# A change to a kernel

A Trainium2 kernel in raw Bass. Each change is traced through the code before it is run; then its result is given, and at the end why.

## The inputs

The reference program's inputs, by name, type and shape:

~~~text
x: float32 [16, 256, 256]
ctx_1024: float32 [16, 256, 256]
g_xattn: float32 [1]
g_ffn: float32 [1]
L0_xattn_W_kv: float32 [512, 256]
L0_xattn_b_kv: float32 [512]
L0_xattn_W_out: float32 [256, 256]
L0_xattn_b_out: float32 [256]
L0_ffn_gate_w: float32 [8, 256]
L0_ffn_w1: float32 [8, 256, 1024]
L0_ffn_w2: float32 [8, 1024, 256]
~~~

## The kernel

This version passes the check below. Parts that the changes do not touch are left out, as marked.

~~~python
from contextlib import ExitStack
import concourse.bass as bass
from concourse import mybir
def flamingo_gated_block_kernel(nc, x, ctx_in, g_xattn, g_ffn, W_kv, b_kv, W_out, b_out, gate_w, w1, w2, out):
    fp32 = mybir.dt.float32
    bf16 = mybir.dt.bfloat16
    f32r = mybir.dt.float32r
    u32 = mybir.dt.uint32
    ALU = mybir.AluOpType
    ACT = mybir.ActivationFunctionType
    AX = mybir.AxisListType
    B, T, D = x.shape
    E, _, F = w1.shape
    P = 128
    H = 16
    DK = D // H
    CAP = 2 * T // E
    G = 4
    BG = B // G
    J = T // P
    TG = BG * J
    DC = D // P
    FC = F // P
    PR = BG // 2
    EARLY, LATE, ROUTING = (11, 11), (12, 13), (4, 12)
    HV, HP = max(LATE), H - min(ROUTING)
    EPS = 1e-5
    Q = 4
    FQ = F // Q
    NT = G * TG
    NE = G * E
    LAG = 3
    XB = 6
    N0 = E + LAG
    R0 = BG * E
    R2 = J * R0
    n1 = NT - N0 + 1
    gl = G - 1
    routing = lambda s: s % TG == 2 and s > TG
    heads = lambda t: ROUTING if routing(t) else LATE if t >= N0 - 1 else EARLY
    assert 2 * CAP == P and TG == E and BG == 4 and n1 == NE - E - 2
    x_t = x.rearrange("b (j p) c -> (b j) p c", p=P)
    c_t = ctx_in.rearrange("b (j p) c -> (b j) p c", p=P)
# ... lines 44 to 47 left out
    w1x_d = nc.dram_tensor("w1_parts", [E * Q, P, 2, DC, FQ], fp32).ap()
    xn_d = [nc.dram_tensor(f"xn_scratch{g}", [TG * P, D], fp32).ap() for g in range(G)]
    es = ExitStack()
    with es:
        def sb(name, shape, dt=fp32):
            return es.enter_context(nc.sbuf_tensor(name, shape, dt))
        def sb_overlaid(first, second):
            with nc.sbuf_tensor(*first) as one:
                pass
            return one, sb(*second)
        def sem(name):
            return es.enter_context(nc.semaphore(name))
        def sems(name, k):
            return [sem(f"{name}{i}") for i in range(k)]
        ident = sb("ident", [P, P])
        minus_ident = sb("minus_ident", [P, P], f32r)
        ones_b = sb("ones_b", [3, P], bf16)
        neg_half = sb("neg_half", [P, 2])
# ... lines 66 to 72 left out
        xt = sb("xt", [P, XB, D])
# ... lines 74 to 86 left out
        S = sb("S", [P, H * DK])
        Sc = sb("Sc", [P, H * DK])
# ... lines 89 to 93 left out
        x2 = sb("x2", [P, 2, D])
        x_junk = sb("x_junk", [P, D])
        x_sum = sb("x_sum", [P, 1])
        x_mean = sb("x_mean", [P, 2])
        x_square = sb("x_square", [P, 1])
        x_shift = sb("x_shift", [P, 1])
        eps = sb("eps", [P, 1])
# ... lines 101 to 103 left out
        x2_mean = sb("x2_mean", [P, 2])
        x2_shift = sb("x2_shift", [P, 1])
        ve = sb("ve", [P, 2])
        rs = sb("rs", [P, 2])
        xn = sb("xn", [P, 2, D])
        xnT = sb("xnT", [P, DC, P])
        lg = sb("lg", [P, J, BG, E])
# ... lines 111 to 129 left out
        w1in, w1s = sb_overlaid(("w1in", [P, Q, 2, DC, FQ], fp32), ("w1s", [P, Q, 2, DC, FQ], f32r))
        w2l, w2s = sb_overlaid(("w2l", [P, 2, FC, D], f32r), ("w2s", [P, 2, FC, D], fp32))
        w1raw = sb("w1raw", [P, 2, Q, DC, FQ])
        w2h = sb("w2h", [P, FC, D], f32r)
        hp0 = sb("hp0", [P, FC, BG * CAP], f32r)
        hh = [hp0[:, :, :], hp1[:, 0:FC * BG * CAP].rearrange("p (f n) -> p f n", f=FC)]
        ys = sb("ys", [P, 2, PR, D])
        bank = [es.enter_context(nc.psum_tensor(f"bank{i}", [P, 512], fp32)) for i in range(8)]
        KV, S0, S1, HB, YB, XT = bank[0:2], bank[2], bank[3], bank[4:6], bank[6], bank[7]
        LB = HB + [YB, XT]
        rest_loaded = sem("rest_loaded")
        setup_loaded, setup_b, gates_loaded, gates_tanh = sem("setup_loaded"), sem("setup_b"), sem("gates_loaded"), sem("gates_tanh")
        ident_ready, consts_ready, base_ready = sem("ident_ready"), sem("consts_ready"), sem("base_ready")
        setup_t, setup_ev = sem("setup_t"), sem("setup_ev")
        bias_rows, bias_step, bias_moved = sem("bias_rows"), sem("bias_step"), sem("bias_moved")
        grec_ready, eps_ready, ve_set, shift_ready = sem("grec_ready"), sem("eps_ready"), sem("ve_set"), sem("shift_ready")
        shift2_ready = sem("shift2_ready")
        x_loaded, c_loaded = sems("x_loaded", XB), sems("c_loaded", 2)
        ctT_psum, ctT_ready, kv_psum, kvs_ready = sem("ctT_psum"), sem("ctT_ready"), sem("kv_psum"), sem("kvs_ready")
        x_step, vex_ready, x2_step, ve_ready, rs_ready = (
            sem("x_step"), sem("vex_ready"), sem("x2_step"), sem("ve_ready"), sem("rs_ready"))
        q_ready, xn_ready = sem("q_ready"), sem("xn_ready")
        prodv_s, prodp_s, tree_s = sem("prodv_s"), sem("prodp_s"), sem("tree_s")
        Sv_done, Sp_done, mx_done, Sc_ready, E_ready, den_done, rden_done = (
            sem("Sv_done"), sem("Sp_done"), sem("mx_done"), sem("Sc_ready"), sem("E_ready"), sem("den_done"), sem("rden_done"))
        cov_done, cop_done, con_ready = sem("cov_done"), sem("cop_done"), sem("con_ready")
        coT_psum, coT_ready, wo_psum, x2_ready = sem("coT_psum"), sem("coT_ready"), sem("wo_psum"), sem("x2_ready")
# ... lines 157 to 168 left out
        raw_loaded, high_made, low_psum, low_made, parts_stored = (
            [sems("raw_even", Q), sems("raw_odd", Q)], sem("high_made"), sem("low_psum"), sem("low_made"), sems("parts_stored", Q))
# ... lines 171 to 175 left out
        def _(sp):
            def load_x(t):
                if t >= XB:
                    sp.wait_ge(x2_ready, t - XB + 1)
                sp.dma_start(xt[:, t % XB, :], x_t[t]).then_inc(x_loaded[t % XB], 16)
            def load_c(t):
                if t >= 2:
                    sp.wait_ge(ctT_psum, t - 1)
                sp.dma_start(ct[:, t % 2, :], c_t[t]).then_inc(c_loaded[t % 2], 16)
            def store_x2(t):
                sp.wait_ge(x2_ready, t + 1)
                sp.dma_start(o_t[t], x2[:, t % 2, :]).then_inc(x2_stored[t % 2], 16)
            def store_xn(t):
                sp.wait_ge(xn_ready, t + 1)
                sp.dma_start(xn_d[t // TG][P * (t % TG):P * (t % TG) + P, :], xn[:, t % 2, :]).then_inc(xn_stored[t % 2], 16)
            def load_w1(n, k):
                if n > 0:
                    sp.wait_ge(h_psum, Q * (n - 1) + k + 1)
                sp.dma_start(w1in[:, k], w1x_d[Q * (n % E) + k]).then_inc(w1_loaded[k], 16)
            def load_raw(e, k):
                if e > 1:
                    sp.wait_ge(low_psum, Q * (e - 2) + k + 1)
                sp.dma_start(w1raw[:, e % 2, k], w1_q[e, k]).then_inc(raw_loaded[e % 2][k], 16)
            def store_parts(e, k):
                sp.wait_ge(low_made, Q * e + k + 1)
                sp.dma_start(w1x_d[Q * e + k], w1s[:, k].bitcast(fp32)).then_inc(parts_stored[k], 16)
            def load_w2(n):
                if n >= 2:
                    sp.wait_ge(y_psum, 2 * (n - 1))
                sp.dma_start(w2s[:, n % 2, :, :], w2_d[n % E]).then_inc(w2_loaded[n % 2], 16)
# ... lines 206 to 228 left out
            for s in range(NT):
                n = s - N0
                if s + 3 < NT:
                    load_c(s + 3)
                if s == N0 - 1:
                    for k in range(Q):
                        sp.wait_ge(parts_stored[k], 16 * E)
                        load_w1(0, k)
                if 0 <= n and n + 1 < NE:
                    for k in range(2):
                        load_w1(n + 1, k)
                if s + 4 < NT:
                    load_x(s + 4)
                if s < E:
                    for k in range(2):
                        store_parts(s, k)
                        if s + 2 < E:
                            load_raw(s + 2, k)
                if 2 <= s <= NT + 1:
                    store_xn(s - 2)
                if s < E:
                    for k in range(2, Q):
                        store_parts(s, k)
                        if s + 2 < E:
                            load_raw(s + 2, k)
                if 0 <= n and n + 1 < NE:
                    for k in range(2, Q):
                        load_w1(n + 1, k)
# ... lines 257 to 277 left out
        def _(pool):
            def share(heads, in0, in1, dst, n_tree, done, root=None):
                full = [P, heads, DK, DK]
                in0, in1 = in0.unsqueeze(1).broadcast_to(full), in1.unsqueeze(2).broadcast_to(full)
                pv = prod_p[:, 0:heads * DK * DK].rearrange("p (h a b) -> p h a b", a=DK, b=DK)
                pool.tensor_tensor(pv, in0, in1, ALU.mult).then_inc(prodp_s, 1)
                if root is not None:
                    rsqrt(root)
                pool.wait_ge(prodp_s, n_tree + 1)
                src = prod_p[:, 0:heads * DK * DK].rearrange("p (r b) -> p r b", b=DK)
                for k, buf in enumerate((tree_a, tree_b, tree_c)):
                    w = DK >> (k + 1)
                    nxt = buf[:, 0:heads * DK * w].rearrange("p (r b) -> p r b", b=w)
                    pool.tensor_tensor(nxt, src[:, :, 0:w], src[:, :, w:2 * w], ALU.add).then_inc(tree_s, 1)
                    pool.wait_ge(tree_s, 3 * n_tree + k + 1)
                    src = nxt
                pool.tensor_tensor(dst.rearrange("p (r b) -> p r b", b=1), src[:, :, 0:1], src[:, :, 1:2], ALU.add).then_inc(done, 1)
            def rsqrt(n):
                if n < NT:
                    pool.wait_ge(vex_ready, n + 1)
                if n >= 3:
                    pool.wait_ge(ve_ready, n - 2)
                if n >= 1:
                    pool.wait_ge(q_ready, min(n, NT))
                if n >= 4:
                    pool.wait_ge(xn_ready, n - 3)
                pool.tensor_tensor(rs[:, :], ve[:, :], neg_half[:, :], ALU.pow).then_inc(rs_ready, 1)
            def scores(t):
                hk = heads(t)[0]
                qi = q[:, t % 2, :].rearrange("p (h d) -> p h d", d=DK)[:, hk:H, :]
                Kv = kvs[:, t % 2, 0:D].rearrange("p (t d) -> p t d", d=DK)
                pool.wait_ge(q_ready, t + 1)
                pool.wait_ge(kvs_ready, t + 1)
                if t > 0:
                    pool.wait_ge(Sc_ready, t)
                share(H - hk, Kv, qi, S[:, hk * DK:H * DK], 2 * t, Sp_done, t + 1 if routing(t) else None)
            def values(t):
                hc = heads(t)[1]
                Vv = kvs[:, t % 2, D:2 * D].rearrange("p (d t) -> p d t", t=DK)
                Ev = Ex[:, :].rearrange("p (h t) -> p h t", t=DK)[:, hc:H, :]
                pool.wait_ge(E_ready, t + 1)
                if t > 0:
                    pool.wait_ge(con_ready, t)
                share(H - hc, Vv, Ev, co[:, hc * DK:H * DK], 2 * t + 1, cop_done)
            def gather(n):
                g, e = n // E, n % E
                if e == 0:
                    pool.wait_ge(ids_ready, 2 * (g + 1))
                    for stored in xn_stored:
                        pool.wait_ge(stored, 16 * (TG // 2) * (g + 1))
                if n >= 2:
                    pool.wait_ge(xt_psum, n - 1)
                for p in range(PR):
                    pool.indirect_dma_start(out=xg[:, n % 2, p, :], out_offset=None, in_=xn_d[g][:, :],
                                            in_offset=bass.IndirectOffsetOnAxis(ap=ids[:, g % 2, p * E + e:p * E + e + 1], axis=0)
                                            ).then_inc(xg_loaded[n % 2][p], 16)
            def add_rows(n):
                g, e = n // E, n % E
                if e == 0:
                    for stored in x2_stored:
                        pool.wait_ge(stored, 16 * (TG // 2) * (g + 1))
                for p in range(PR):
                    pool.wait_ge(y_ready, 2 * n + p + 1)
                    if n > 0:
                        pool.wait_ge(added[p], 16 * n)
                    pool.indirect_dma_start(out=out_rows[:, :],
                                            out_offset=bass.IndirectOffsetOnAxis(ap=ids[:, g % 2, p * E + e:p * E + e + 1], axis=0),
                                            in_=ys[:, n % 2, p, :], in_offset=None, element_offset=g * TG * P * D,
                                            compute_op=ALU.add).then_inc(added[p], 16)
            def rows_in(s):
                m = s - E - 1
                if m >= 0 and m % E != 0 and m < NE:
                    gather(m)
            def first_rows_in(s):
                m = s - E - 2
                if m >= 0 and m % E == 0 and m < NE:
                    gather(m)
            def rows_out(s):
                if 0 <= s - N0 - 2 < NE:
                    add_rows(s - N0 - 2)
# ... lines 358 to 374 left out
            for s in range(NT):
                scores(s)
                if not routing(s):
                    rsqrt(s + 1)
                rows_out(s)
                first_rows_in(s)
                if not routing(s):
                    rows_in(s)
                values(s)
                if routing(s):
                    rows_in(s)
            rsqrt(NT + 1)
            gather(n1 + 1)
            rsqrt(NT + 2)
            add_rows(n1 - 3)
            add_rows(n1 - 2)
            gather(n1 + 2)
# ... lines 392 to 400 left out
        def _(dve):
            def wait_apart(sem, value):
                dve.wait_ge(sem, value)
                dve.memset(spare[:, :], 0.0)
            def products(heads, in0, in1, dst, n, done):
                full = [P, heads, DK, DK]
                in0, in1 = in0.unsqueeze(1).broadcast_to(full), in1.unsqueeze(2).broadcast_to(full)
                pv = prod_v[:, 0:heads * DK * DK].rearrange("p (h a b) -> p h a b", a=DK, b=DK)
                dve.tensor_tensor(pv, in0, in1, ALU.mult).then_inc(prodv_s, 1)
                dve.wait_ge(prodv_s, n + 1)
                dve.tensor_reduce(dst, prod_v[:, 0:heads * DK * DK].rearrange("p (r b) -> p r b", b=DK), axis=AX.X, op=ALU.add).then_inc(done, 1)
            def residual(t):
                dve.wait_ge(wo_psum, t + 1)
                if t >= 2:
                    dve.wait_ge(x2_stored[t % 2], 16 * (t // 2))
                dve.scalar_tensor_tensor(x2[:, t % 2, :], S0[:, 0:D], tanh_g[:, 0:1], xt[:, t % XB, :],
                                         ALU.mult, ALU.add).then_inc(x2_ready, 1)
            def tile(t):
                hk, hc = heads(t)
                kvp = KV[t % 2]
                row_max, row_rec = kvp[:, 0:H], kvp[:, H:2 * H]
                Kp = kvp[:, 0:D].rearrange("p (t d) -> p t d", d=DK)
                Vp = kvp[:, D:2 * D].rearrange("p (d t) -> p d t", t=DK)
                qi = q[:, t % 2, :].rearrange("p (h d) -> p h d", d=DK)[:, 0:hk, :]
                Ev = Ex[:, :].rearrange("p (h t) -> p h t", t=DK)
                dve.wait_ge(kvs_ready, t + 1)
                dve.wait_ge(q_ready, t + 1)
                products(hk, Kp, qi, S[:, 0:hk * DK], 2 * t, Sv_done)
                if routing(t):
                    choose_tokens(t // TG - 1)
                dve.wait_ge(Sp_done, t + 1)
                dve.wait_ge(Sv_done, t + 1)
                Sv = S[:, :].rearrange("p (h t) -> p h t", t=DK)
                dve.reduce_max(row_max, Sv, AX.X).then_inc(mx_done, 1)
                dve.wait_ge(mx_done, t + 1)
                if t > 0:
                    dve.wait_ge(E_ready, t)
                dve.tensor_tensor(Sc[:, :].rearrange("p (h t) -> p h t", t=DK), Sv,
                                  row_max.unsqueeze(2).broadcast_to([P, H, DK]), ALU.subtract).then_inc(Sc_ready, 1)
                if t > 0:
                    residual(t - 1)
                if routing(t):
# ... lines 443 to 509 left out
            def choose_tokens(g):
                take_probs(g)
                top_rounds(g, range(CAP // 8))
                lists_out(g)
# ... lines 514 to 587 left out
        def _(act):
            def copy(dst, src, done):
                act.activation(dst, src, ACT.Copy).then_inc(done, 1)
            def take_ctT(t):
                act.wait_ge(ctT_psum, t + 1)
                copy(ctT[:, :, :].rearrange("p c t -> p (c t)"), S0[:, 0:D], ctT_ready)
            def take_kv(t):
                act.wait_ge(kv_psum, t + 1)
                if t >= 2:
                    act.wait_ge(cop_done, t - 1)
                copy(kvs[:, t % 2, :], KV[t % 2][:, :], kvs_ready)
            def exponentials(t):
                act.wait_ge(Sc_ready, t + 1)
                if t > 0:
                    act.wait_ge(cov_done, t)
                    act.wait_ge(cop_done, t)
                act.activation(Ex[:, :], Sc[:, :], ACT.Exp, scale=DK ** -0.5).then_inc(E_ready, 1)
            def take_coT(t):
                act.wait_ge(coT_psum, t + 1)
                copy(coT[:, :, :].rearrange("p c t -> p (c t)"), S1[:, 0:D], coT_ready)
            def x_stats(t):
                act.wait_ge(x_loaded[t % XB], 16 * (t // XB) + 16)
                act.activation(x_junk[:, :], xt[:, t % XB, :], ACT.Copy, accum_out=x_sum[:, :]).then_inc(x_step, 1)
                act.wait_ge(x_step, 3 * t + 1)
                act.activation(x_mean[:, t % 2:t % 2 + 1], x_sum[:, :], ACT.Copy, scale=-1.0 / D).then_inc(x_step, 1)
                act.wait_ge(x_step, 3 * t + 2)
                act.activation(x_junk[:, :], xt[:, t % XB, :], ACT.Square, bias=x_mean[:, t % 2:t % 2 + 1],
                               accum_out=x_square[:, :]).then_inc(x_step, 1)
                act.wait_ge(x_step, 3 * t + 3)
                if t > 0:
                    act.wait_ge(rs_ready, t)
                act.activation(ve[:, 0:1], x_square[:, :], ACT.Identity, bias=eps[:, :], scale=1.0 / D).then_inc(vex_ready, 1)
            def x2_stats(t):
                act.wait_ge(x2_ready, t + 1)
                act.activation(x_junk[:, :], x2[:, t % 2, :], ACT.Copy, accum_out=x2_sum[:, :]).then_inc(x2_step, 1)
                act.wait_ge(x2_step, 3 * t + 1)
                act.activation(x2_mean[:, t % 2:t % 2 + 1], x2_sum[:, :], ACT.Copy, scale=-1.0 / D).then_inc(x2_step, 1)
                act.wait_ge(x2_step, 3 * t + 2)
                act.activation(x_junk[:, :], x2[:, t % 2, :], ACT.Square, bias=x2_mean[:, t % 2:t % 2 + 1],
                               accum_out=x2_square[:, :]).then_inc(x2_step, 1)
                act.wait_ge(x2_step, 3 * t + 3)
                act.wait_ge(rs_ready, t + 3)
                act.activation(ve[:, 1:2], x2_square[:, :], ACT.Identity, bias=eps[:, :], scale=1.0 / D).then_inc(ve_ready, 1)
            def make_q(t):
                act.wait_ge(rs_ready, t + 1)
                act.activation(x_shift[:, :], x_mean[:, t % 2:t % 2 + 1], ACT.Copy, scale=rs[:, 0:1]).then_inc(shift_ready, 1)
                act.wait_ge(shift_ready, t + 1)
                if t >= 2:
                    act.wait_ge(Sv_done, t - 1)
                    act.wait_ge(Sp_done, t - 1)
                act.activation(q[:, t % 2, :], xt[:, t % XB, :], ACT.Identity, bias=x_shift[:, :], scale=rs[:, 0:1]).then_inc(q_ready, 1)
            def make_xn(t):
                act.wait_ge(rs_ready, t + 4)
                act.activation(x2_shift[:, :], x2_mean[:, t % 2:t % 2 + 1], ACT.Copy, scale=rs[:, 1:2]).then_inc(shift2_ready, 1)
                act.wait_ge(shift2_ready, t + 1)
                if t >= 2:
                    act.wait_ge(xnT_psum, t - 1)
                    act.wait_ge(xn_stored[t % 2], 16 * (t // 2))
                act.activation(xn[:, t % 2, :], x2[:, t % 2, :], ACT.Identity, bias=x2_shift[:, :], scale=rs[:, 1:2]).then_inc(xn_ready, 1)
            def take_xnT(t):
                act.wait_ge(xnT_psum, t + 1)
                copy(xnT[:, :, :].rearrange("p c t -> p (c t)"), S1[:, 0:D], xnT_ready)
            def take_logits(t):
                act.wait_ge(lg_psum, t + 1)
                i = t % TG
                copy(lg[:, i % J, i // J, :], S1[:, D:D + E], lg_ready)
            def gate_exp(g):
                act.wait_ge(gstep, 3 * g + 2)
                act.activation(pe_[:, :, :, :].rearrange("p j b e -> p (j b e)"),
                               lgs[:, :, :, :].rearrange("p j b e -> p (j b e)"), ACT.Exp).then_inc(gexp_ready, 1)
            def take_xh(n):
                act.wait_ge(xt_psum, n + 1)
                copy(xin[:, n % 2, 0].rearrange("p c n -> p (c n)"), XT[:, :], xh_ready)
            def gelu(n, k):
                act.wait_ge(h_psum, Q * n + k + 1)
                act.activation(hT[:, n % 2, 2 * k:2 * k + 2, :].rearrange("p f n -> p (f n)"), HB[k % 2][:, :], ACT.Gelu).then_inc(h_ready, 1)
# ... lines 664 to 673 left out
            def make_high(e, k):
                act.wait_ge(raw_loaded[e % 2][k], 16 * (e // 2 + 1))
                if e > 0:
                    act.wait_ge(parts_stored[k], 16 * e)
                copy(w1s[:, k, 0], w1raw[:, e % 2, k], high_made)
            def take_low(e, k):
                act.wait_ge(low_psum, Q * e + k + 1)
                copy(w1s[:, k, 1], LB[k][:, :].rearrange("p (c f) -> p c f", c=DC), low_made)
            for a in range(DC):
                rows = W_kv[2 * P * a:2 * P * (a + 1), :].rearrange("(n two) c -> two n c", two=2)
                for kv in range(2):
# ... lines 685 to 703 left out
            make_q(0)
            take_ctT(1)
            x_stats(1)
            for s in range(N0 - 1):
                if s > 0:
                    take_coT(s - 1)
                take_kv(s + 1)
                if s < E:
                    make_high(s, 0)
                    make_high(s, 1)
                exponentials(s)
                if s < E:
                    take_low(s, 0)
                    take_low(s, 1)
                make_q(s + 1)
                if s >= 2:
                    make_xn(s - 2)
                if s < E:
                    make_high(s, 2)
                    make_high(s, 3)
                x_stats(s + 2)
                if s >= 2:
                    take_xnT(s - 2)
                if s < E:
                    take_low(s, 2)
                    take_low(s, 3)
                if s >= 2:
                    take_logits(s - 2)
                if routing(s + 1):
                    gate_exp(s // TG - 1)
                take_ctT(s + 2)
                if s >= 1:
                    x2_stats(s - 1)
            for s in range(N0 - 1, NT):
                n = s - N0
                if routing(s):
# ... lines 740 to 743 left out
                    take_coT(s - 1)
                    take_kv(s + 1)
                    make_xn(s - 2)
                    x_stats(s + 2)
                    make_q(s + 1)
                    act.activation(exp_warm[:, :], tanh_g[:, 0:1], ACT.Exp)
                    take_xnT(s - 2)
# ... lines 751 to 768 left out
                exponentials(s)
                take_xh(n + 1)
                make_xn(s - 2)
                if s + 2 < NT:
                    x_stats(s + 2)
                if routing(s + 1):
                    make_q(s + 1)
                take_xnT(s - 2)
# ... lines 777 to 825 left out
        def _(pe):
            def transposes(dst, src, n):
                for c in range(n):
                    ins = pe.transpose(dst[:, P * c:P * (c + 1)], src[:, P * c:P * (c + 1)], ident[:, :])
                return ins
            def ctx_transposes(t):
                pe.wait_ge(c_loaded[t % 2], 16 * (t // 2) + 16)
                if 2 <= t <= N0:
                    pe.wait_ge(ctT_ready, t)
                    pe.wait_ge(x2_ready, t - 2)
                elif t > N0:
                    pe.wait_ge(x2_ready, t - 2)
                transposes(S0, ct[:, t % 2, :], DC).then_inc(ctT_psum, 1)
            def project_kv(t):
                pe.wait_ge(ctT_ready, t + 1)
                if t >= 2:
                    pe.wait_ge(cov_done, t - 1)
                for c in range(DC):
                    pe.matmul(KV[t % 2][:, :], ctT[:, c, :], wkvT[:, c, :], start=(c == 0), stop=False)
                if t == 0:
                    pe.wait_ge(bias_step, 5)
                    for k in range(3):
                        ins = pe.matmul(KV[0][:, :], ones_b[0:1, :], bias_pc[0:1, k, 0:2 * D], start=False, stop=(k == 2))
                    ins.then_inc(kv_psum, 1)
                    return
                if t == 1:
                    pe.wait_ge(bias_moved, 3 * 16)
                pe.matmul(KV[t % 2][:, :], ones_b[:, :], bias_b[:, 0:2 * D], start=False, stop=True).then_inc(kv_psum, 1)
            def co_transposes(t):
                pe.wait_ge(con_ready, t + 1)
                if t >= 2:
                    pe.wait_ge(lg_ready, t - 1)
                transposes(S1, con[:, :], DC).then_inc(coT_psum, 1)
            def project_out(t):
                pe.wait_ge(coT_ready, t + 1)
                for c in range(DC):
                    pe.matmul(S0[:, 0:D], coT[:, c, :], woT[:, c, :], start=(c == 0), stop=False)
                pe.matmul(S0[:, 0:D], ones_b[:, :], bias_b[:, 2 * D:3 * D], start=False, stop=True).then_inc(wo_psum, 1)
            def xn_transposes(t):
                pe.wait_ge(xn_ready, t + 1)
                if t == NT - 1:
                    pe.wait_ge(lg_ready, t)
                transposes(S1, xn[:, t % 2, :], DC).then_inc(xnT_psum, 1)
            def logits(t):
                pe.wait_ge(xnT_ready, t + 1)
                for c in range(DC):
                    ins = pe.matmul(S1[:, D:D + E], xnT[:, c, :], gwT[:, c, :], start=(c == 0), stop=(c == DC - 1))
                ins.then_inc(lg_psum, 1)
            def prob_transposes(g):
                pe.wait_ge(pr_ready, g + 1)
                pe.wait_ge(xin_ready, E * g if g < gl else n1 + 1)
                pe.transpose(XT[0:R2, 0:P], pr[:, :, :, :].rearrange("p j b e -> p (j b e)"), ident[:, :]).then_inc(prT_psum, 1)
            def route_columns(g):
                pe.wait_ge(lists_ready, 2 * (g + 1))
                pe.wait_ge(xin_ready, E * g)
                for v in range(2):
                    ins = pe.matmul(XT[:, T + R0 * v:T + R0 * (v + 1)], lists2[:, v].rearrange("r b s -> r (b s)"),
                                    ident[0:R0, 0:R0], start=True, stop=True)
                ins.then_inc(route_psum, 1)
            def token_transposes(n):
                if n >= 1:
                    pe.wait_ge(xin_ready, n)
                if n % E == 0:
                    pe.wait_ge(gts_ready, 2 * (n // E + 1))
                if n == NE - E - 1:
                    pe.wait_ge(work_ready, G)
                for p in range(PR):
                    pe.wait_ge(xg_loaded[n % 2][p], 16 * (n // 2 + 1))
                    for c in range(DC):
                        ins = pe.transpose(XT[:, D * c + P * p:D * c + P * (p + 1)], xg[:, n % 2, p, P * c:P * (c + 1)], ident[:, :])
                ins.then_inc(xt_psum, 1)
            def hidden(n, k):
                pe.wait_ge(w1_loaded[k], 16 * (n + 1))
                if k == 0:
                    pe.wait_ge(xin_ready, n + 1)
                if 4 * n + k >= 2:
                    pe.wait_ge(h_ready, 4 * n + k - 1)
                terms = [(c, w, x_) for c in range(DC) for w, x_ in ((0, 0), (0, 1), (1, 0))]
                for f in range(2):
                    for m, (c, w, x_) in enumerate(terms):
                        ins = pe.matmul(HB[k % 2][:, D * f:D * (f + 1)], w1in[:, k, w, c, P * f:P * (f + 1)].bitcast(f32r),
                                        xin[:, n % 2, x_, c, :], start=(m == 0), stop=(m == len(terms) - 1))
                ins.then_inc(h_psum, 1)
# ... lines 909 to 930 left out
                ins.then_inc(y_psum, 1)
            def low_part(e, k):
                pe.wait_ge(high_made, Q * e + k + 1)
                if e > 0:
                    pe.wait_ge(low_made, Q * (e - 1) + k + 1)
                pe.matmul(LB[k][:, :], ident[:, :], w1raw[:, e % 2, k].rearrange("p c f -> p (c f)"), start=True, stop=False)
                pe.matmul(LB[k][:, :], minus_ident[:, :], w1s[:, k, 0].rearrange("p c f -> p (c f)"),
                          start=False, stop=True).then_inc(low_psum, 1)
            pe.wait_ge(ident_ready, 2)
            ctx_transposes(0)
            pe.wait_ge(setup_loaded, 4 * 16)
            for c in range(DC):
# ... lines 943 to 954 left out
            pe.wait_ge(setup_ev, 2 * DC)
            pe.wait_ge(minus_ready, 1)
            for s in range(N0 - 1):
                if s > 0:
                    co_transposes(s - 1)
                project_kv(s + 1)
                if s > 0:
                    project_out(s - 1)
                if s < E:
                    for k in range(2):
                        low_part(s, k)
                if s >= 2:
                    xn_transposes(s - 2)
                if s < E:
                    for k in range(2, Q):
                        low_part(s, k)
                if s >= 2:
                    logits(s - 2)
                ctx_transposes(s + 2)
            pe.wait_ge(low_made, Q * E)
            for s in range(N0 - 1, NT):
                n = s - N0
                if n >= 0 and s + 1 < NT:
                    ctx_transposes(s + 1)
                if routing(s):
                    prob_transposes(s // TG - 1)
                if n >= 0:
                    hidden(n, 0)
                    hidden(n, 1)
                co_transposes(s - 1)
                if s + 1 < NT:
                    project_kv(s + 1)
                project_out(s - 1)
                if not routing(s):
                    token_transposes(n + 1)
                if n >= 1:
                    outputs(n - 1, 0)
# ... lines 992 to 1044 left out
_INS = ['x', 'ctx_1024', 'g_xattn', 'g_ffn', 'L0_xattn_W_kv', 'L0_xattn_b_kv', 'L0_xattn_W_out', 'L0_xattn_b_out',
        'L0_ffn_gate_w', 'L0_ffn_w1', 'L0_ffn_w2']
_OUTS = [((16, 256, 256), 'float32')]
def kernel(**inputs):
# ... lines 1049 to 1054 left out
    for name in _INS:
        a = _np.ascontiguousarray(inputs[name])
        arrays[f"in_{name}_dram"] = a
        args.append(nc.dram_tensor(f"in_{name}_dram", a.shape, _mybir.dt.from_np(a.dtype), kind="ExternalInput").ap())
    for i, (shape, dtype) in enumerate(_OUTS):
        dt = _mybir.dt.from_np(_np.dtype(dtype))
        args.append(nc.dram_tensor(f"out_{i}_dram", shape, dt, kind="ExternalOutput").ap())
# ... lines 1062 to 1066 left out
~~~

## The check

Each version is built for the chip and then run in the instruction-level simulator with its race detector on. The run must end, and the outputs must be finite and agree with the reference within bounds. A version can fail by a data race, a semaphore race, a deadlock, NaN or inf, wrong values, a read of memory that it has not written, or a refusal by the build. The simulator fills memory that was never written with NaN and refuses most reads of bytes that still belong to an earlier tile.

## Change 1, to the kernel above

~~~diff
--- before.py
+++ after.py
@@ -22,7 +22,8 @@
     DC = D // P
     FC = F // P
     PR = BG // 2
-    EARLY, LATE, ROUTING = (11, 11), (12, 13), (4, 12)
+    START, EARLY, LATE, FIRST_ROUTING, ROUTING = (11, 11), (12, 11), (12, 13), (9, 8), (4, 12)
+    HR = 8
     HV, HP = max(LATE), H - min(ROUTING)
     EPS = 1e-5
     Q = 4
@@ -37,7 +38,11 @@
     n1 = NT - N0 + 1
     gl = G - 1
     routing = lambda s: s % TG == 2 and s > TG
-    heads = lambda t: ROUTING if routing(t) else LATE if t >= N0 - 1 else EARLY
+    summed = lambda t: 0 < t < N0
+    heads = lambda t: (START if t == 0 else FIRST_ROUTING if t == N0 - 1 else EARLY if t < N0 - 1 else
+                       ROUTING if routing(t) else LATE)
+    Sc_count = lambda t: t + 1 + min(t, N0 - 1)
+    quarters = lambda s: [divmod(i, Q) for i in range(3 * s, min(3 * s + 3, Q * E))]
     assert 2 * CAP == P and TG == E and BG == 4 and n1 == NE - E - 2
     x_t = x.rearrange("b (j p) c -> (b j) p c", p=P)
     c_t = ctx_in.rearrange("b (j p) c -> (b j) p c", p=P)
@@ -94,7 +99,8 @@
         x2 = sb("x2", [P, 2, D])
         x_junk = sb("x_junk", [P, D])
         x_sum = sb("x_sum", [P, 1])
-        x_mean = sb("x_mean", [P, 2])
+        sum_max = sb("sum_max", [P, HR])
+        x_mean = sb("x_mean", [P, 4])
         x_square = sb("x_square", [P, 1])
         x_shift = sb("x_shift", [P, 1])
         eps = sb("eps", [P, 1])
@@ -104,7 +110,7 @@
         x2_mean = sb("x2_mean", [P, 2])
         x2_shift = sb("x2_shift", [P, 1])
         ve = sb("ve", [P, 2])
-        rs = sb("rs", [P, 2])
+        rs = sb("rs", [P, 2, 2])
         xn = sb("xn", [P, 2, D])
         xnT = sb("xnT", [P, DC, P])
         lg = sb("lg", [P, J, BG, E])
@@ -131,12 +137,13 @@
         w2l, w2s = sb_overlaid(("w2l", [P, 2, FC, D], f32r), ("w2s", [P, 2, FC, D], fp32))
         w1raw = sb("w1raw", [P, 2, Q, DC, FQ])
         w2h = sb("w2h", [P, FC, D], f32r)
-        hp0 = sb("hp0", [P, FC, BG * CAP], f32r)
+        hp0, prod_s = sb_overlaid(("hp0", [P, FC, BG * CAP], f32r), ("prod_s", [P, DK * HR * DK], fp32))
         hh = [hp0[:, :, :], hp1[:, 0:FC * BG * CAP].rearrange("p (f n) -> p f n", f=FC)]
         ys = sb("ys", [P, 2, PR, D])
         bank = [es.enter_context(nc.psum_tensor(f"bank{i}", [P, 512], fp32)) for i in range(8)]
         KV, S0, S1, HB, YB, XT = bank[0:2], bank[2], bank[3], bank[4:6], bank[6], bank[7]
-        LB = HB + [YB, XT]
+        LB = HB + [XT]
+        SP = YB[:, 0:HR * DK]
         rest_loaded = sem("rest_loaded")
         setup_loaded, setup_b, gates_loaded, gates_tanh = sem("setup_loaded"), sem("setup_b"), sem("gates_loaded"), sem("gates_tanh")
         ident_ready, consts_ready, base_ready = sem("ident_ready"), sem("consts_ready"), sem("base_ready")
@@ -150,6 +157,7 @@
             sem("x_step"), sem("vex_ready"), sem("x2_step"), sem("ve_ready"), sem("rs_ready"))
         q_ready, xn_ready = sem("q_ready"), sem("xn_ready")
         prodv_s, prodp_s, tree_s = sem("prodv_s"), sem("prodp_s"), sem("tree_s")
+        prods_ready, sums_psum = sem("prods_ready"), sem("sums_psum")
         Sv_done, Sp_done, mx_done, Sc_ready, E_ready, den_done, rden_done = (
             sem("Sv_done"), sem("Sp_done"), sem("mx_done"), sem("Sc_ready"), sem("E_ready"), sem("den_done"), sem("rden_done"))
         cov_done, cop_done, con_ready = sem("cov_done"), sem("cop_done"), sem("con_ready")
@@ -191,6 +199,8 @@
             def load_w1(n, k):
                 if n > 0:
                     sp.wait_ge(h_psum, Q * (n - 1) + k + 1)
+                if n < E:
+                    sp.wait_ge(parts_stored[k], 16 * (n + 1))
                 sp.dma_start(w1in[:, k], w1x_d[Q * (n % E) + k]).then_inc(w1_loaded[k], 16)
             def load_raw(e, k):
                 if e > 1:
@@ -232,25 +242,22 @@
                     load_c(s + 3)
                 if s == N0 - 1:
                     for k in range(Q):
-                        sp.wait_ge(parts_stored[k], 16 * E)
                         load_w1(0, k)
                 if 0 <= n and n + 1 < NE:
                     for k in range(2):
                         load_w1(n + 1, k)
                 if s + 4 < NT:
                     load_x(s + 4)
-                if s < E:
-                    for k in range(2):
-                        store_parts(s, k)
-                        if s + 2 < E:
-                            load_raw(s + 2, k)
+                for e, k in quarters(s)[0:1]:
+                    store_parts(e, k)
+                    if e + 2 < E:
+                        load_raw(e + 2, k)
                 if 2 <= s <= NT + 1:
                     store_xn(s - 2)
-                if s < E:
-                    for k in range(2, Q):
-                        store_parts(s, k)
-                        if s + 2 < E:
-                            load_raw(s + 2, k)
+                for e, k in quarters(s)[1:3]:
+                    store_parts(e, k)
+                    if e + 2 < E:
+                        load_raw(e + 2, k)
                 if 0 <= n and n + 1 < NE:
                     for k in range(2, Q):
                         load_w1(n + 1, k)
@@ -295,13 +302,13 @@
             def rsqrt(n):
                 if n < NT:
                     pool.wait_ge(vex_ready, n + 1)
-                if n >= 3:
-                    pool.wait_ge(ve_ready, n - 2)
-                if n >= 1:
-                    pool.wait_ge(q_ready, min(n, NT))
                 if n >= 4:
-                    pool.wait_ge(xn_ready, n - 3)
-                pool.tensor_tensor(rs[:, :], ve[:, :], neg_half[:, :], ALU.pow).then_inc(rs_ready, 1)
+                    pool.wait_ge(ve_ready, n - 3)
+                if n >= 2:
+                    pool.wait_ge(q_ready, min(n - 1, NT))
+                if n >= 6:
+                    pool.wait_ge(xn_ready, n - 5)
+                pool.tensor_tensor(rs[:, n % 2, :], ve[:, :], neg_half[:, :], ALU.pow).then_inc(rs_ready, 1)
             def scores(t):
                 hk = heads(t)[0]
                 qi = q[:, t % 2, :].rearrange("p (h d) -> p h d", d=DK)[:, hk:H, :]
@@ -309,8 +316,8 @@
                 pool.wait_ge(q_ready, t + 1)
                 pool.wait_ge(kvs_ready, t + 1)
                 if t > 0:
-                    pool.wait_ge(Sc_ready, t)
-                share(H - hk, Kv, qi, S[:, hk * DK:H * DK], 2 * t, Sp_done, t + 1 if routing(t) else None)
+                    pool.wait_ge(Sc_ready, Sc_count(t - 1))
+                share(H - hk, Kv, qi, S[:, hk * DK:H * DK], 2 * t, Sp_done, 1 if t == 0 else t + 2 if routing(t) else None)
             def values(t):
                 hc = heads(t)[1]
                 Vv = kvs[:, t % 2, D:2 * D].rearrange("p (d t) -> p d t", t=DK)
@@ -375,7 +382,7 @@
             for s in range(NT):
                 scores(s)
                 if not routing(s):
-                    rsqrt(s + 1)
+                    rsqrt(s + 2)
                 rows_out(s)
                 first_rows_in(s)
                 if not routing(s):
@@ -383,9 +390,9 @@
                 values(s)
                 if routing(s):
                     rows_in(s)
-            rsqrt(NT + 1)
+            rsqrt(NT + 2)
             gather(n1 + 1)
-            rsqrt(NT + 2)
+            rsqrt(NT + 3)
             add_rows(n1 - 3)
             add_rows(n1 - 2)
             gather(n1 + 2)
@@ -409,6 +416,17 @@
                 dve.tensor_tensor(pv, in0, in1, ALU.mult).then_inc(prodv_s, 1)
                 dve.wait_ge(prodv_s, n + 1)
                 dve.tensor_reduce(dst, prod_v[:, 0:heads * DK * DK].rearrange("p (r b) -> p r b", b=DK), axis=AX.X, op=ALU.add).then_inc(done, 1)
+            def summed_products(t, half):
+                h0, h1 = HR // 2 * half, HR // 2 * (half + 1)
+                full = [P, DK, HR // 2, DK]
+                Kp = KV[t % 2][:, 0:D].rearrange("p (t d) -> p d t", d=DK).unsqueeze(2).broadcast_to(full)
+                qi = q[:, t % 2, :].rearrange("p (h d) -> p d h", d=DK)[:, :, h0:h1].unsqueeze(3).broadcast_to(full)
+                pv = prod_s[:, :].rearrange("p (d h t) -> p d h t", d=DK, t=DK)[:, :, h0:h1, :]
+                dve.wait_ge(kvs_ready, t + 1)
+                dve.wait_ge(q_ready, t + 1)
+                if t > 1:
+                    dve.wait_ge(sums_psum, t - 1)
+                dve.tensor_tensor(pv, Kp, qi, ALU.mult).then_inc(prods_ready, 1)
             def residual(t):
                 dve.wait_ge(wo_psum, t + 1)
                 if t >= 2:
@@ -421,22 +439,35 @@
                 row_max, row_rec = kvp[:, 0:H], kvp[:, H:2 * H]
                 Kp = kvp[:, 0:D].rearrange("p (t d) -> p t d", d=DK)
                 Vp = kvp[:, D:2 * D].rearrange("p (d t) -> p d t", t=DK)
-                qi = q[:, t % 2, :].rearrange("p (h d) -> p h d", d=DK)[:, 0:hk, :]
+                h0 = HR if summed(t) else 0
+                qi = q[:, t % 2, :].rearrange("p (h d) -> p h d", d=DK)[:, h0:hk, :]
                 Ev = Ex[:, :].rearrange("p (h t) -> p h t", t=DK)
                 dve.wait_ge(kvs_ready, t + 1)
                 dve.wait_ge(q_ready, t + 1)
-                products(hk, Kp, qi, S[:, 0:hk * DK], 2 * t, Sv_done)
+                products(hk - h0, Kp, qi, S[:, h0 * DK:hk * DK], 2 * t, Sv_done)
+                if summed(t + 1):
+                    summed_products(t + 1, 0)
                 if routing(t):
                     choose_tokens(t // TG - 1)
+                if t > 0:
+                    dve.wait_ge(E_ready, t)
+                Sv = S[:, :].rearrange("p (h t) -> p h t", t=DK)
+                Sd = Sc[:, :].rearrange("p (h t) -> p h t", t=DK)
+                if summed(t):
+                    dve.wait_ge(sums_psum, t)
+                    Sm = SP.rearrange("p (h t) -> p h t", t=DK)
+                    dve.reduce_max(sum_max[:, :], Sm, AX.X).then_inc(mx_done, 1)
+                    dve.wait_ge(mx_done, Sc_count(t) - 1)
+                    dve.tensor_tensor(Sd[:, 0:HR], Sm, sum_max[:, :].unsqueeze(2).broadcast_to([P, HR, DK]),
+                                      ALU.subtract).then_inc(Sc_ready, 1)
                 dve.wait_ge(Sp_done, t + 1)
                 dve.wait_ge(Sv_done, t + 1)
-                Sv = S[:, :].rearrange("p (h t) -> p h t", t=DK)
-                dve.reduce_max(row_max, Sv, AX.X).then_inc(mx_done, 1)
-                dve.wait_ge(mx_done, t + 1)
-                if t > 0:
-                    dve.wait_ge(E_ready, t)
-                dve.tensor_tensor(Sc[:, :].rearrange("p (h t) -> p h t", t=DK), Sv,
-                                  row_max.unsqueeze(2).broadcast_to([P, H, DK]), ALU.subtract).then_inc(Sc_ready, 1)
+                dve.reduce_max(row_max[:, h0:H], Sv[:, h0:H], AX.X).then_inc(mx_done, 1)
+                dve.wait_ge(mx_done, Sc_count(t))
+                dve.tensor_tensor(Sd[:, h0:H], Sv[:, h0:H], row_max[:, h0:H].unsqueeze(2).broadcast_to([P, H - h0, DK]),
+                                  ALU.subtract).then_inc(Sc_ready, 1)
+                if summed(t + 1):
+                    summed_products(t + 1, 1)
                 if t > 0:
                     residual(t - 1)
                 if routing(t):
@@ -597,7 +628,7 @@
                     act.wait_ge(cop_done, t - 1)
                 copy(kvs[:, t % 2, :], KV[t % 2][:, :], kvs_ready)
             def exponentials(t):
-                act.wait_ge(Sc_ready, t + 1)
+                act.wait_ge(Sc_ready, Sc_count(t))
                 if t > 0:
                     act.wait_ge(cov_done, t)
                     act.wait_ge(cop_done, t)
@@ -609,9 +640,9 @@
                 act.wait_ge(x_loaded[t % XB], 16 * (t // XB) + 16)
                 act.activation(x_junk[:, :], xt[:, t % XB, :], ACT.Copy, accum_out=x_sum[:, :]).then_inc(x_step, 1)
                 act.wait_ge(x_step, 3 * t + 1)
-                act.activation(x_mean[:, t % 2:t % 2 + 1], x_sum[:, :], ACT.Copy, scale=-1.0 / D).then_inc(x_step, 1)
+                act.activation(x_mean[:, t % 4:t % 4 + 1], x_sum[:, :], ACT.Copy, scale=-1.0 / D).then_inc(x_step, 1)
                 act.wait_ge(x_step, 3 * t + 2)
-                act.activation(x_junk[:, :], xt[:, t % XB, :], ACT.Square, bias=x_mean[:, t % 2:t % 2 + 1],
+                act.activation(x_junk[:, :], xt[:, t % XB, :], ACT.Square, bias=x_mean[:, t % 4:t % 4 + 1],
                                accum_out=x_square[:, :]).then_inc(x_step, 1)
                 act.wait_ge(x_step, 3 * t + 3)
                 if t > 0:
@@ -626,24 +657,24 @@
                 act.activation(x_junk[:, :], x2[:, t % 2, :], ACT.Square, bias=x2_mean[:, t % 2:t % 2 + 1],
                                accum_out=x2_square[:, :]).then_inc(x2_step, 1)
                 act.wait_ge(x2_step, 3 * t + 3)
-                act.wait_ge(rs_ready, t + 3)
+                act.wait_ge(rs_ready, t + 4)
                 act.activation(ve[:, 1:2], x2_square[:, :], ACT.Identity, bias=eps[:, :], scale=1.0 / D).then_inc(ve_ready, 1)
             def make_q(t):
                 act.wait_ge(rs_ready, t + 1)
-                act.activation(x_shift[:, :], x_mean[:, t % 2:t % 2 + 1], ACT.Copy, scale=rs[:, 0:1]).then_inc(shift_ready, 1)
+                act.activation(x_shift[:, :], x_mean[:, t % 4:t % 4 + 1], ACT.Copy, scale=rs[:, t % 2, 0:1]).then_inc(shift_ready, 1)
                 act.wait_ge(shift_ready, t + 1)
                 if t >= 2:
                     act.wait_ge(Sv_done, t - 1)
                     act.wait_ge(Sp_done, t - 1)
-                act.activation(q[:, t % 2, :], xt[:, t % XB, :], ACT.Identity, bias=x_shift[:, :], scale=rs[:, 0:1]).then_inc(q_ready, 1)
+                act.activation(q[:, t % 2, :], xt[:, t % XB, :], ACT.Identity, bias=x_shift[:, :], scale=rs[:, t % 2, 0:1]).then_inc(q_ready, 1)
             def make_xn(t):
-                act.wait_ge(rs_ready, t + 4)
-                act.activation(x2_shift[:, :], x2_mean[:, t % 2:t % 2 + 1], ACT.Copy, scale=rs[:, 1:2]).then_inc(shift2_ready, 1)
+                act.wait_ge(rs_ready, t + 5)
+                act.activation(x2_shift[:, :], x2_mean[:, t % 2:t % 2 + 1], ACT.Copy, scale=rs[:, t % 2, 1:2]).then_inc(shift2_ready, 1)
                 act.wait_ge(shift2_ready, t + 1)
                 if t >= 2:
                     act.wait_ge(xnT_psum, t - 1)
                     act.wait_ge(xn_stored[t % 2], 16 * (t // 2))
-                act.activation(xn[:, t % 2, :], x2[:, t % 2, :], ACT.Identity, bias=x2_shift[:, :], scale=rs[:, 1:2]).then_inc(xn_ready, 1)
+                act.activation(xn[:, t % 2, :], x2[:, t % 2, :], ACT.Identity, bias=x2_shift[:, :], scale=rs[:, t % 2, 1:2]).then_inc(xn_ready, 1)
             def take_xnT(t):
                 act.wait_ge(xnT_psum, t + 1)
                 copy(xnT[:, :, :].rearrange("p c t -> p (c t)"), S1[:, 0:D], xnT_ready)
@@ -678,7 +709,7 @@
                 copy(w1s[:, k, 0], w1raw[:, e % 2, k], high_made)
             def take_low(e, k):
                 act.wait_ge(low_psum, Q * e + k + 1)
-                copy(w1s[:, k, 1], LB[k][:, :].rearrange("p (c f) -> p c f", c=DC), low_made)
+                copy(w1s[:, k, 1], LB[(Q * e + k) % 3][:, :].rearrange("p (c f) -> p c f", c=DC), low_made)
             for a in range(DC):
                 rows = W_kv[2 * P * a:2 * P * (a + 1), :].rearrange("(n two) c -> two n c", two=2)
                 for kv in range(2):
@@ -704,36 +735,34 @@
             make_q(0)
             take_ctT(1)
             x_stats(1)
+            x_stats(2)
+            make_q(1)
             for s in range(N0 - 1):
+                parts = quarters(s)
+                take_kv(s + 1)
                 if s > 0:
                     take_coT(s - 1)
-                take_kv(s + 1)
-                if s < E:
-                    make_high(s, 0)
-                    make_high(s, 1)
+                make_high(*parts[0])
+                make_high(*parts[1])
+                take_low(*parts[0])
                 exponentials(s)
-                if s < E:
-                    take_low(s, 0)
-                    take_low(s, 1)
-                make_q(s + 1)
+                if s + 2 < N0:
+                    make_q(s + 2)
                 if s >= 2:
                     make_xn(s - 2)
-                if s < E:
-                    make_high(s, 2)
-                    make_high(s, 3)
-                x_stats(s + 2)
+                take_low(*parts[1])
+                make_high(*parts[2])
+                if s >= 1:
+                    x2_stats(s - 1)
+                x_stats(s + 3)
                 if s >= 2:
                     take_xnT(s - 2)
-                if s < E:
-                    take_low(s, 2)
-                    take_low(s, 3)
+                take_low(*parts[2])
                 if s >= 2:
                     take_logits(s - 2)
                 if routing(s + 1):
                     gate_exp(s // TG - 1)
                 take_ctT(s + 2)
-                if s >= 1:
-                    x2_stats(s - 1)
             for s in range(N0 - 1, NT):
                 n = s - N0
                 if routing(s):
@@ -744,7 +773,11 @@
                     take_coT(s - 1)
                     take_kv(s + 1)
                     make_xn(s - 2)
-                    x_stats(s + 2)
+                    x_stats(s + 3)
+                    for e, k in quarters(s):
+                        make_high(e, k)
+                    for e, k in quarters(s):
+                        take_low(e, k)
                     make_q(s + 1)
                     act.activation(exp_warm[:, :], tanh_g[:, 0:1], ACT.Exp)
                     take_xnT(s - 2)
@@ -769,8 +802,8 @@
                 exponentials(s)
                 take_xh(n + 1)
                 make_xn(s - 2)
-                if s + 2 < NT:
-                    x_stats(s + 2)
+                if s + 3 < NT:
+                    x_stats(s + 3)
                 if routing(s + 1):
                     make_q(s + 1)
                 take_xnT(s - 2)
@@ -874,6 +907,8 @@
             def prob_transposes(g):
                 pe.wait_ge(pr_ready, g + 1)
                 pe.wait_ge(xin_ready, E * g if g < gl else n1 + 1)
+                if g == 0:
+                    pe.wait_ge(low_made, Q * E - 2)
                 pe.transpose(XT[0:R2, 0:P], pr[:, :, :, :].rearrange("p j b e -> p (j b e)"), ident[:, :]).then_inc(prT_psum, 1)
             def route_columns(g):
                 pe.wait_ge(lists_ready, 2 * (g + 1))
@@ -931,11 +966,19 @@
                 ins.then_inc(y_psum, 1)
             def low_part(e, k):
                 pe.wait_ge(high_made, Q * e + k + 1)
-                if e > 0:
-                    pe.wait_ge(low_made, Q * (e - 1) + k + 1)
-                pe.matmul(LB[k][:, :], ident[:, :], w1raw[:, e % 2, k].rearrange("p c f -> p (c f)"), start=True, stop=False)
-                pe.matmul(LB[k][:, :], minus_ident[:, :], w1s[:, k, 0].rearrange("p c f -> p (c f)"),
+                i = Q * e + k
+                if i >= 3:
+                    pe.wait_ge(low_made, i - 2)
+                pe.matmul(LB[i % 3][:, :], ident[:, :], w1raw[:, e % 2, k].rearrange("p c f -> p (c f)"), start=True, stop=False)
+                pe.matmul(LB[i % 3][:, :], minus_ident[:, :], w1s[:, k, 0].rearrange("p c f -> p (c f)"),
                           start=False, stop=True).then_inc(low_psum, 1)
+            def score_sums(t):
+                pe.wait_ge(prods_ready, 2 * t)
+                if t > 1:
+                    pe.wait_ge(Sc_ready, Sc_count(t - 1))
+                for d in range(DK):
+                    ins = pe.matmul(SP, ident[:, :], prod_s[:, HR * DK * d:HR * DK * (d + 1)], start=(d == 0), stop=(d == DK - 1))
+                ins.then_inc(sums_psum, 1)
             pe.wait_ge(ident_ready, 2)
             ctx_transposes(0)
             pe.wait_ge(setup_loaded, 4 * 16)
@@ -955,29 +998,29 @@
             pe.wait_ge(setup_ev, 2 * DC)
             pe.wait_ge(minus_ready, 1)
             for s in range(N0 - 1):
+                parts = quarters(s)
                 if s > 0:
                     co_transposes(s - 1)
                 project_kv(s + 1)
+                low_part(*parts[0])
                 if s > 0:
                     project_out(s - 1)
-                if s < E:
-                    for k in range(2):
-                        low_part(s, k)
+                low_part(*parts[1])
                 if s >= 2:
                     xn_transposes(s - 2)
-                if s < E:
-                    for k in range(2, Q):
-                        low_part(s, k)
+                score_sums(s + 1)
+                low_part(*parts[2])
                 if s >= 2:
                     logits(s - 2)
                 ctx_transposes(s + 2)
-            pe.wait_ge(low_made, Q * E)
             for s in range(N0 - 1, NT):
                 n = s - N0
                 if n >= 0 and s + 1 < NT:
                     ctx_transposes(s + 1)
                 if routing(s):
                     prob_transposes(s // TG - 1)
+                if n == 0:
+                    pe.wait_ge(low_made, Q * E)
                 if n >= 0:
                     hidden(n, 0)
                     hidden(n, 1)
@@ -985,6 +1028,8 @@
                 if s + 1 < NT:
                     project_kv(s + 1)
                 project_out(s - 1)
+                for e, k in quarters(s):
+                    low_part(e, k)
                 if not routing(s):
                     token_transposes(n + 1)
                 if n >= 1:
~~~

### Trace

1. The diff, in order.
 - Head splits change. `summed`, `Sc_count` and `quarters` are added.
 - `sum_max` is added. `x_mean` gets 4 columns and `rs` two slots.
 - `prod_s` is overlaid on `hp0`. `LB` shrinks to HB plus XT, and `SP` is 128 columns of YB.
 - Semaphores `prods_ready` and `sums_psum` are added.
 - SP: `load_w1` waits on `parts_stored[k]` per expert, the `16 * E` wait at `s == N0 - 1` is removed, and stores go by `quarters`.
 - Pool: `rsqrt` runs one tile earlier, and `Sc_ready` thresholds use `Sc_count`.
 - DVE: `summed_products` is added and the softmax is split in two.
 - ACT: new order, `x_stats(s + 3)`, parts by `quarters`.
 - PE: `low_part` uses three banks, `score_sums` is added, and the `low_made` wait moves to `n == 0`.

2. Sizes. B=16, T=256 and D=256 come from the output shape. J=2, and BG=4 gives TG=8=E. NT=NE=32 and N0=11. `hidden` takes two 128-column blocks per quarter into one bank, so FQ=256 and FC=8. `quarters(0)` is indices 0..2, `quarters(9)` is 27..29 and `quarters(10)` is 30, 31, that is (7,2) and (7,3). All 32 are covered. `routing(10)` is true, so ACT handles those last two in its routing branch.

3. Do the overlaid sizes agree? `hp0` is 8·256·4 = 8192 bytes and `prod_s` is 16·8·16·4 = 8192 bytes. They agree. The first writer of `hp0` is in left-out lines, so its order after `score_sums(10)` is not judged.

4. Is the summed score right and legal? `prod_s` is laid out (d, h, t), 128 columns per d. `score_sums` adds 16 slices through `ident` in fp32 into `SP`, with `start` at d=0 and `stop` at d=15. That is sum over d of K[t,d]·q[h,d]. `summed_products` has one PSUM input (KV) and one SBUF input (q), which the Trainium skill's PSUM page allows (at most one PSUM tensor input on VectorE). `row_max` overwrites K columns of `KV[t % 2]` only in `tile(t)`, after both halves for t ran in `tile(t-1)` and after `Sv_done`. This closes.

5. Can `prod_s` or `SP` be overwritten early? Half 0 for t waits `sums_psum` ≥ t-1, so the sums of tile t-1 have been made. `score_sums(t)` waits `Sc_ready` ≥ `Sc_count(t-1)`, after which `SP` of t-1 has been consumed. `Sc_count` is 1, 3, 5, …, 21 for t=0..10 and t+11 afterwards, which matches one increment at t=0, two for t=1..10 and one beyond. Closed.

6. Does the new order deadlock? In `tile(s)`, half 0 needs `kvs_ready` s+2. ACT now issues `take_kv(s + 1)` first in trip s, needing `kv_psum` s+2, from `project_kv(s + 1)` after `co_transposes(s - 1)`, which needs only `con_ready` s. `score_sums(s + 1)` needs half 1 of `tile(s)`, after the subtraction. PE issues `project_out(s - 1)` before it, so `residual(s - 1)` can run. `make_q(s + 2)` needs `rs_ready` s+3, from `rsqrt(s + 2)` in Pool trip s, whose `vex_ready` s+3 comes from `x_stats(s + 2)` in ACT trip s-1. For the prelude, `x_stats(2)` needs `rs_ready` 2, given by the root 1 inside `scores(0)`. No cycle shows in the printed lines.

7. Are the `rs` and `x_mean` slots safe? `rsqrt(n)` overwrites slot n%2 after `q_ready` n-1 (q of n-2) and `xn_ready` n-5 (xn of n-6), the two readers of `rsqrt(n-2)`. `make_xn(t)` reads `rsqrt(t+4)`, same parity. The tail ends with `rsqrt(35)`, making `rs_ready` 36, the value `make_xn(31)` needs. With `x_stats(s + 3)` ahead of `make_q(s + 1)`, columns s+1..s+3 of `x_mean` are live, and four are enough.

8. Are the three `LB` banks safe? `low_part` i waits `low_made` i-2, so quarter i-3 has left the bank. XT last holds i=29, and `prob_transposes(0)` waits `low_made` 30. Quarters 30 and 31 use the two HB banks, and `hidden(0, 0)` follows `low_made` 32. Closed.

9. What did the removed wait at `s == N0 - 1` protect? The unchanged line is `w1in, w1s = sb_overlaid(("w1in", ...), ("w1s", ...))`: `w1in[:, k]` and `w1s[:, k]` are the same bytes. Formerly `sp.wait_ge(parts_stored[k], 16 * E)`, value 128, held `load_w1(0, k)` until the last store had read `w1s[:, k]`. Now `load_w1(0, k)` has n=0, skips the `h_psum` wait, and waits `parts_stored[k]` ≥ 16. That is only expert 0's store. It covers the DRAM read of `w1x_d[k]`, not the SBUF bytes being written.

10. Is there another order for k=2? SP trip 10 runs `load_w1(0, 0..3)` before its own `quarters(10)` stores. Quarter (7,2) is then not yet stored. ACT's `make_high(7, 2)` in the routing branch waits `raw_loaded[1][2]` ≥ 64 and `parts_stored[2]` ≥ 112, then writes `w1s[:, 2, 0]`; `take_low` writes `w1s[:, 2, 1]`. Neither waits on `w1_loaded`. The load waits on neither `high_made` nor `low_made`. The SP waits before the load, such as `load_c(13)` on `ctT_psum` 12 and the trip-9 stores on `low_made` up to 30, all precede quarter 30. So the DMA write of `w1in[:, 2]` and ACT's write of `w1s[:, 2]` are unordered. k=3 is alike.

11. What of k=0 and k=1? Stores (7,0) and (7,1), indices 28 and 29, are issued in SP trip 9. Both stores and loads are on SP, but the Trainium skill's DMA page says that a queue does not order two DMAs and only the completion semaphore does. Value 16 says nothing of the eighth store, so its read of `w1s` can overlap the load's write.

12. Could that quarter also be lost? If the load lands first, ACT writes expert 7's parts over expert 0's, and `hidden(0, 2)` multiplies by the wrong weights. In the other order the store sends expert 0's bytes as expert 7's. Wrong numbers would follow, but the unordered accesses come first under a race detector.

13. Forecast: the reordering, counts and new PSUM uses hold in the printed lines. The loss of the full `parts_stored` wait leaves `w1in` loads racing with `w1s` writes and stores on the same bytes. It does not depend on a particular schedule, so a data race is expected.

Verdict before the run: it fails with a data race (chance of passing: 4 in 100).

### Result

The version failed with a data race.

~~~text
RaceCondition: Single-core race (core 0)
WRITE(w1s) without proper synchronization with prior op WRITE(w1in) that updates w1_loaded2 to 16, but this WRITE only waited on w1_loaded2 >= 0. The prior op is SDMA packets on HWDGE queue of SP (qSPDynamicHW) engines 0,1,2,3,4,5,6,7,8,9,10,11,12,13,14,15 (#122 on engine 0).
Prior Instruction I-269 :  SP DMACopy wait:S[parts_stored2]>=16 out=[dt.float32@w1in_set+2048:[[4096, 128], [1, 1024]]] in=[dt.float32@w1_parts_set+262144:[[1024, 128], [1, 1024]]] queue=qSPDynamicHW mode=Copy oob_is_err=True cce_op=AluOpType.bypass single_packet=False ant_dge_precooked=True  update:S[w1_loaded2]+=16
Current Instruction I-4480 : ACT Activation wait:S[parts_stored2]>=112 out=[dt.float32r@w1s_set+2048:[[4096, 128], [1, 512]]] in=[dt.float32@w1raw_set+3072:[[4096, 128], [1, 512]], 0, 1, 0] func=ActivationFunctionType.Copy  update:S[high_made]++1
~~~

## Trying a fix

Steps 9 and 10 found it: load I-269, on `parts_stored2` >= 16, and ACT's I-4480, on >= 112, write the same `w1s`/`w1in` bytes unordered. The loads need the full 128 and must follow trip 10's stores, or SP blocks itself.

~~~diff
--- before.py
+++ after.py
@@ -200,6 +200,6 @@
                 if n > 0:
                     sp.wait_ge(h_psum, Q * (n - 1) + k + 1)
-                if n < E:
-                    sp.wait_ge(parts_stored[k], 16 * (n + 1))
+                if n == 0:
+                    sp.wait_ge(parts_stored[k], 16 * E)
                 sp.dma_start(w1in[:, k], w1x_d[Q * (n % E) + k]).then_inc(w1_loaded[k], 16)
             def load_raw(e, k):
@@ -241,7 +241,4 @@
                 if s + 3 < NT:
                     load_c(s + 3)
-                if s == N0 - 1:
-                    for k in range(Q):
-                        load_w1(0, k)
                 if 0 <= n and n + 1 < NE:
                     for k in range(2):
@@ -259,4 +256,7 @@
                     if e + 2 < E:
                         load_raw(e + 2, k)
+                if s == N0 - 1:
+                    for k in range(Q):
+                        load_w1(0, k)
                 if 0 <= n and n + 1 < NE:
                     for k in range(2, Q):
~~~

Each first load now follows all eight stores of its quarter, hence ACT's writes and PE's reads of `w1s`; later loads follow on the same queue's issuer. Stores (7,2) and (7,3) are issued before the wait for 128, and their `low_made` 31 and 32 need no w1 load, so no cycle shows. The remaining risk is a second fault in left-out lines, such as the first use of `hp0`. Chance of passing: 84 in 100.

The patched version passed the check.

The pass confirms that the full wait, with the loads moved behind trip 10's stores, removes the reported race without a deadlock; the patched version was not run on a chip. It cures the fault, but moves all four loads. "must follow trip 10's stores" holds for k = 2 and 3 only: stores (7,0) and (7,1) are issued in trip 9, so loads 0 and 1 could wait for 128 before trip 10's stores without blocking SP. No run tested a hunk alone.

## Why change 1 failed

The rule comes from `w1in, w1s = sb_overlaid(...)`: a load into `w1in[:, k]` must come after the last write and the last read of `w1s[:, k]`. Before the change, `sp.wait_ge(parts_stored[k], 16 * E)` supplied that order. The count in `16 * (n + 1)` fits the DRAM source that the load reads, not the SBUF bytes that it writes.

A chip would be harmed: a DMA and ACT write the same SBUF bytes in either order, so expert 0's or expert 7's weights can be lost.

The trace in hindsight. The forecast was right, and steps 9 and 10 decided it. A side remark in step 6 is false: it says `co_transposes(s - 1)` "needs only `con_ready` s". For s >= 3 it also waits `lg_ready` >= s - 2, through `if t >= 2`; `logits(s - 3)` and `take_logits(s - 3)` stand in trip s - 1, so no cycle follows. Step 11 is too broad. Value 16 does not cover the eighth store of k = 0 and 1, but within one ring, that is one queue of one DMA engine, a later packet's write comes after an earlier packet's read. The store's read and the load's write of the same bytes are therefore unordered only where their packets run on different engines. The message does not report this pair, and the patched version's full wait orders it in any case. Step 12's wrong numbers were not run. Step 3 left the first writer of `hp0` open because of left-out lines; the patched version passed the check with the overlay in place, though the printed lines still do not show what orders that write.

To carry over. When a wait on a count of stores is lowered, check whether it also guarded the bytes of an overlaid buffer: here the DRAM source was covered by 16, but for k = 2 and 3 ACT's last writes of the SBUF destination were covered by 128 and not by 16.
